# A change to a kernel

A Trainium2 kernel in raw Bass for eight cores. Each change is traced through the code before it is run; then its result is given, and at the end why.

## The inputs

From the reference program:

~~~python
kernel_name = 'mk_seq_postln_d4_jaxref_r8_f7c715'
~~~

The reference program's inputs, by name, type and shape, before any split over the cores:

~~~text
L0_attn_x: float32 [4, 512, 128]
L0_attn_W_in: float32 [128, 512]
L0_attn_b_in: float32 [512]
L0_attn_conv_w: float32 [256, 1, 4]
L0_attn_conv_b: float32 [256]
L0_attn_A: float32 [256, 16]
L0_attn_C: float32 [256, 16]
L0_attn_Dp: float32 [256]
L0_attn_W_out: float32 [256, 128]
L0_attn_b_out: float32 [128]
L0_ffn_router_w: float32 [128, 8]
L0_ffn_router_bias: float32 []
L0_ffn_gate_w: float32 [8, 128, 64]
L0_ffn_up_w: float32 [8, 128, 64]
L0_ffn_down_w: float32 [8, 64, 128]
L0_ffn_s_gate_w: float32 [128, 256]
L0_ffn_s_up_w: float32 [128, 256]
L0_ffn_s_down_w: float32 [256, 128]
L1_attn_w_in: float32 [128, 128]
L1_attn_w_out: float32 [128, 128]
L1_attn_w_gate: float32 [128, 128]
L1_attn_b_gate: float32 [128]
L1_attn_log_decay: float32 [64]
L1_attn_frequency: float32 [64]
L1_attn_coupling: float32 [4, 16, 16]
L1_attn_w_mlp1: float32 [512, 128]
L1_attn_b_mlp1: float32 [512]
L1_attn_w_mlp2: float32 [128, 512]
L1_attn_b_mlp2: float32 [128]
L1_attn_ln1_g: float32 [128]
L1_attn_ln1_b: float32 [128]
L1_attn_ln2_g: float32 [128]
L1_attn_ln2_b: float32 [128]
L1_ffn_W_fc: float32 [512, 128]
L1_ffn_ln_w: float32 [512]
L1_ffn_ln_b: float32 [512]
L1_ffn_W_proj: float32 [128, 512]
L2_attn_wq: float32 [1024, 128]
L2_attn_bq: float32 [1024]
L2_attn_wk: float32 [1024, 128]
L2_attn_bk: float32 [1024]
L2_attn_wv: float32 [1024, 128]
L2_attn_bv: float32 [1024]
L2_attn_wo: float32 [128, 1024]
L2_attn_bo: float32 [128]
L2_ffn_W1: float32 [128, 512]
L2_ffn_b1: float32 [512]
L2_ffn_W2: float32 [512, 128]
L2_ffn_b2: float32 [128]
L3_attn_Wq: float32 [128, 128]
L3_attn_bq: float32 [128]
L3_attn_Wk: float32 [128, 128]
L3_attn_bk: float32 [128]
L3_attn_Wv: float32 [128, 128]
L3_attn_bv: float32 [128]
L3_attn_Wo: float32 [128, 128]
L3_attn_bo: float32 [128]
L3_attn_Wfc: float32 [128, 128]
L3_attn_bfc: float32 [128]
L3_attn_proj: float32 [16, 8]
L3_ffn_Wqkv: float32 [6, 128, 3072]
L3_ffn_q_scale: float32 [6, 64]
L3_ffn_k_scale: float32 [6, 64]
L3_ffn_Wo: float32 [6, 1024, 128]
L3_ffn_ln_g: float32 [6, 128]
L3_ffn_ln_b: float32 [6, 128]
L3_ffn_W1: float32 [6, 128, 682]
L3_ffn_b1: float32 [6, 682]
L3_ffn_W2: float32 [6, 341, 128]
L3_ffn_b2: float32 [6, 128]
~~~

## The kernel

This version passes the check below. Parts that the changes do not touch are left out, as marked.

~~~python
from contextlib import ExitStack, contextmanager
from functools import partial
import numpy as np
import concourse.bass as bass
from concourse import mybir
F32 = mybir.dt.float32
BF16 = mybir.dt.bfloat16
I32 = mybir.dt.int32
ALU = mybir.AluOpType
ACT = mybir.ActivationFunctionType
AX_X = mybir.AxisListType.X
ds = bass.ds
P = 128
CORES, BATCHES = 8, 4
SHARED = CORES // BATCHES
B, L, D = 1, 512, 128
NT = L // P
LN_EPS = 1e-5
BANKS, BANK = 8, 512
FIRST_SEMAPHORES, END_SEMAPHORES = (110, 182), 256
MASKED = -1e30
LARGEST = 3e38
class Signals:
    def __init__(self, nc, ctx, stage, names, first, end):
        self.nums = []
        self.of = {}
        for i, n in enumerate(names.split()):
            assert first + i < end
            s = ctx.enter_context(nc.semaphore(f"{stage}_{n}", num=first + i))
            self.nums.append(s.num)
            self.of[n] = s
    def __getitem__(self, name):
        return self.of[name]
STAGES = ("rec", "moe", "eig", "tern", "att", "mlp", "rf", "lay")
@contextmanager
def stage(nc, name, signals):
    turn = STAGES.index(name) % 2
    first, end = FIRST_SEMAPHORES[turn], (*FIRST_SEMAPHORES, END_SEMAPHORES)[turn + 1]
    with ExitStack() as ctx:
        s = Signals(nc, ctx, name, signals, first, end)
        with nc.Block(no_gpsimd_drain=True) as block:
            yield block, s
        used = range(min(s.nums), max(s.nums) + 1)
        if name == STAGES[-1]:
            nc.all_engine_barrier(sems_to_clear=used)
        else:
            nc.gpsimd.sem_clear(used)
NORM_SIGNALS = " sum_ready stats_ready moments_ready eps_added rstd_ready"
class NormBuffers:
    def __init__(self, sb):
        self.r = sb("norm_sum", [P, NT, D])
        self.stats = sb("norm_stats", [P, NT, 6])
        self.moments = sb("norm_moments", [P, NT, 2])
        self.veps = sb("norm_veps", [P, NT])
        self.rstd = sb("norm_rstd", [P, NT])
WARM_START, WARM_MIX, WARM_CHECK, WARM_EXPERTS, WARM_NORM, WARM_GATE, WARM_LAYERS = 9, 2, 4, 16, 8, 18, 12
WARM_ROOTS, WARM_BARRIER, WARM_TERNARY, WARM_FEATURES, WARM_COPY = (6, 2), 3, 14, 10, 3
SOFT_EXPERTS, SOFT_RELU = 2, 1
ROOTS = ((0, NT - 2), (NT - 2, NT))
def vector_moments(e, s, nb, value, round_=0):
    for t in range(NT):
        e.wait_ge(s["sum_ready"], NT * round_ + t + 1)
        e.bn_stats(nb.stats[:, t], value(t)).then_inc(s["stats_ready"], 1)
    for t in range(NT):
        e.wait_ge(s["stats_ready"], NT * round_ + t + 1)
        e.bn_aggr(nb.moments[:, t], nb.stats[:, t]).then_inc(s["moments_ready"], 1)
def pool_rstd(e, s, nb, half, eps=LN_EPS, round_=0, scale=1.0):
    for i, (first, end) in enumerate(ROOTS):
        tiles, n = slice(first, end), len(ROOTS) * round_ + i + 1
        e.wait_ge(s["moments_ready"], NT * round_ + end)
        e.tensor_scalar(nb.veps[:, tiles], nb.moments[:, tiles, 1], scale, eps, ALU.mult, ALU.add).then_inc(s["eps_added"], 1)
        e.wait_ge(s["eps_added"], n)
        e.tensor_tensor(nb.rstd[:, tiles], nb.veps[:, tiles], half.to_broadcast([P, end - first]), ALU.pow).then_inc(s["rstd_ready"], 1)
def vector_normalize(e, s, nb, value, out, round_=0, signal=None):
    for i, (first, end) in enumerate(ROOTS):
        e.wait_ge(s["rstd_ready"], len(ROOTS) * round_ + i + 1)
        for t in range(first, end):
            normed = e.tensor_scalar(out(t), value(t), nb.moments[:, t, 0:1], nb.rstd[:, t:t + 1], ALU.subtract, ALU.mult)
            if signal is not None:
                normed.then_inc(s[signal], 1)
E0 = 256
NS = 16
TAPS = 4
SCAN_STEPS = 8
NEWTON_STEPS = 7
CHECKED = NEWTON_STEPS - 2
NEWTON_TOLERANCE = 4e-6
ROWS = 32
PARTS0 = P // ROWS
STEPS0 = L // PARTS0
EC = E0 // P
def recurrence_stage(nc, ps, x_dram, xT_dram, x_all, W, C, CE, half, nb, next_xT, zeros, eg, ternary, ident_bf, mask_bf):
    with ExitStack() as ctx:
        sbl = lambda n, shape, dtype=F32: ctx.enter_context(nc.sbuf_tensor(n, shape, dtype))
        xT = sbl("r_xT", [P, TAPS - 1 + L])
        mixed = sbl("r_mixed", [P, EC, TAPS, ROWS])
        mix = sbl("r_mix", [P, TAPS * ROWS])
        tap_bias = sbl("r_tap_bias", [P, EC, TAPS])
# ... lines 99 to 125 left out
        with stage(nc, "rec", names) as (block, s):
# ... lines 127 to 139 left out
            def _(e):
                def project(c):
                    e.matmul(ps[3 + c][:], W["L0_W_in"][:, c * P:(c + 1) * P], xT[:, TAPS - 1:], start=True, stop=True).then_inc(s["xp_psum"], 1)
                def gate(c, i):
                    half = slice(L // 2 * i, L // 2 * (i + 1))
                    mm = e.matmul(ps[6 + c][:, half], W["L0_W_in"][:, E0 + c * P:E0 + (c + 1) * P], xT[:, TAPS - 1:][:, half],
# ... lines 146 to 148 left out
                def convolve(first, end):
                    for n in range(first, end):
# ... lines 151 to 156 left out
                def bring_down(k):
# ... lines 158 to 162 left out
                    end = h[:, STEPS0:] if k == 0 else step[:, STEPS0 - 1:]
                    e.matmul(starts, down[:], end, start=(k == 0), stop=True, skip_group_check=True).then_inc(s["start_ready"], 1)
                e.wait_ge(s["zeros_ready"], 1)
                keep_warm(e, zeros, ps[7], WARM_START)
# ... lines 167 to 172 left out
                keep_warm(e, zeros, ps[7], WARM_MIX)
# ... lines 174 to 181 left out
                for j in range(PARTS0):
                    first = 0 if j == 0 else TAPS - 1
                    for c in range(EC):
                        mm = e.matmul(u[ROWS * j:ROWS * (j + 1)], W["L0_A"][:, ROWS * c:ROWS * (c + 1)], bias[:, c, first:first + STEPS0],
# ... lines 186 to 209 left out
                keep_warm(e, zeros, ps[6], WARM_CHECK)
# ... lines 211 to 230 left out
            def _(e):
# ... lines 232 to 237 left out
                e.tensor_tensor(mixed[:], W["L0_A"].rearrange("p (c n) -> p c n", n=ROWS).unsqueeze(2).to_broadcast(all_taps),
                                W["L0_conv_w"].rearrange("p (c k) -> p c k", k=TAPS).unsqueeze(3).to_broadcast(all_taps),
# ... lines 240 to 283 left out
            def _(e):
# ... lines 285 to 290 left out
                e.preload_act_table_set("sigmoid_and_others")
                e.wait_ge(s["w_loaded"], 16)
                e.activation(powers.mag[:], W["L1_log_decay"], ACT.Sigmoid).then_inc(s["mag_ready"], 1)
                e.preload_act_table_set("trig_and_small")
# ... lines 295 to 300 left out
                for k in range(NEWTON_STEPS):
# ... lines 302 to 312 left out
                    elif k == CHECKED:
                        e.wait_ge(s["residual_ready"], CHECKED + 1)
                        e.activation(spare[:], residual[:], ACT.Square, scale=1.0 / NEWTON_TOLERANCE, accum_out=norm2[:]).then_inc(s["norm2_ready"], 1)
# ... lines 316 to 339 left out
                e.preload_act_table_set("exp_and_others")
                scalar_copy_next(e, s, next_xT, (ps[1], ps[2]))
            @block.gpsimd
            def _(e):
# ... lines 344 to 347 left out
                per_tap = lambda column: column.unsqueeze(2).to_broadcast([P, EC, TAPS])
# ... lines 349 to 352 left out
                e.tensor_copy(bias[:, :, TAPS:], bias[:, :, TAPS - 1:TAPS].to_broadcast([P, EC, STEPS0 - 1])).then_inc(s["bias_ready"], 1)
# ... lines 354 to 360 left out
                for c in range(EC):
                    e.tensor_tensor(diagonal[:, c], C["ident"].unsqueeze(1).to_broadcast(square_taps),
                                    taps[:, c].unsqueeze(2).to_broadcast(square_taps), ALU.mult).then_inc(s["diagonal_ready"], 1)
# ... lines 364 to 366 left out
                e.tensor_tensor(xb[:], x_all[:], W["L0_b_out"].unsqueeze(1).to_broadcast([P, NT, D]), ALU.add).then_inc(s["xb_ready"], 1)
# ... lines 368 to 370 left out
                pool_rstd(e, s, nb, half)
# ... lines 372 to 386 left out
class PowerBuffers:
    def __init__(self, sb):
        self.phase, self.turns, self.rest, self.half, self.sq, self.sin, self.hold = (
            sb(f"pow_{k}", [P, CH]) for k in ("phase", "turns", "rest", "half", "sq", "sin", "hold"))
# ... lines 391 to 407 left out
def scalar_sines(e, s, b):
    e.wait_ge(s["rest_ready"], 1)
    e.activation(b.sin[:], b.rest[:], ACT.Sin).then_inc(s["sines_ready"], 1)
    e.activation(b.half[:], b.rest[:], ACT.Sin, scale=0.5).then_inc(s["sines_ready"], 1)
    e.preload_act_table_set("sigmoid_and_others")
def vector_decay(e, s, W, b, eg):
# ... lines 414 to 416 left out
    e.tensor_copy(eg.decay[:], b.hold[:].unsqueeze(1).to_broadcast([P, NCH, CH]))
def vector_power(e, s, W, b, eg, step):
    if step == 0:
        e.wait_ge(s["sines_ready"], 2)
        e.tensor_tensor(b.sq[:], b.half[:], b.half[:], ALU.mult).then_inc(s["power_step"], 1)
# ... lines 422 to 455 left out
def pool_ternary(e, s, W, b):
    then = counted(e, s["ternary_step"])
    for i, name in enumerate(TERNARY):
# ... lines 459 to 484 left out
def scalar_copy_next(e, s, xT, banks, ln=None):
    for i, cols in enumerate((slice(0, (NT - 1) * P), slice((NT - 1) * P, L))):
# ... lines 487 to 489 left out
        else:
            e.activation(xT[:, cols], banks[i][:, cols], ACT.Identity, bias=ln[:, 1:2], scale=ln[:, 0:1])
def vector_finish(e, s, nb, y, x, x_all, relu=False, round_=0, signal=None):
    for step in range(NT + 2):
# ... lines 494 to 504 left out
        if step >= 2:
            t = step - 2
            e.wait_ge(s["stats_ready"], NT * round_ + t + 1)
            e.bn_aggr(nb.moments[:, t], nb.stats[:, t]).then_inc(s["moments_ready"], 1)
    vector_normalize(e, s, nb, lambda t: nb.r[:, t], lambda t: x_all[:, t], round_=round_, signal=signal)
NE, TOPK = 8, 4
# ... lines 511 to 515 left out
def experts_stage(nc, ps, x_all, W, C, half, nb, xT, zeros, ternary, W_later, ident_bf):
    with ExitStack() as ctx:
# ... lines 518 to 541 left out
        bc = lambda ap, shape: ap.to_broadcast(shape)
        with stage(nc, "moe", names) as (block, s):
# ... lines 544 to 600 left out
            def _(e):
                e.wait_ge(s["shifted"], 1)
                e.activation(ex[:], lg[:], ACT.Exp).then_inc(s["exp_ready"], 1)
                e.preload_act_table_set("silu_and_others")
# ... lines 605 to 610 left out
                e.preload_act_table_set("sigmoid_and_others")
                scalar_copy_next(e, s, xT, (ps[0], ps[3]), W["L1_ln1"])
            @block.vector
            def _(e):
# ... lines 615 to 638 left out
                first = bc(C["comes_first"].rearrange("p (i j) -> p i j", j=NE).unsqueeze(1), s4)
                e.tensor_tensor(gt[:], other, own, ALU.is_gt)
                routed(e.tensor_tensor(eq[:], other, own, ALU.is_equal))
                routed(e.tensor_tensor(eq[:], eq[:], first, ALU.mult))
# ... lines 643 to 668 left out
                for t in range(NT):
                    e.tensor_scalar(x_all[:, t], nb.r[:, t], nb.moments[:, t, 0:1], own_rstd[:, t:t + 1], ALU.subtract, ALU.mult)
            @block.gpsimd
            def _(e):
                e.tensor_copy(pair_bf[:], C["pair_of_expert"][0:PARTS * NE]).then_inc(s["pair_ready"], 1)
                pool_ternary(e, s, W, ternary)
                pool_rstd(e, s, nb, half, eps=LN_EPS * LN_EPS, scale=1 + LN_EPS)
                e.tensor_scalar(own_eps[:], nb.moments[:, :, 1], LN_EPS, None, ALU.add).then_inc(s["own_eps"], 1)
                e.wait_ge(s["own_eps"], 1)
                e.tensor_tensor(own_rstd[:], own_eps[:], half.to_broadcast([P, NT]), ALU.pow).then_inc(s["own_rstd"], 1)
def eigen_stage(nc, ps, x_all, W, C, half, nb, xT, zeros, eg):
    with ExitStack() as ctx:
# ... lines 681 to 690 left out
        HALF_L, HALF_N, HALF_T = L // 2, NCH // 2, NT // 2
        wide = [P, HALF_N, CH]
        bc = lambda ap: ap.unsqueeze(1).to_broadcast(wide)
# ... lines 694 to 697 left out
        tiles = lambda i: slice(HALF_T * i, HALF_T * (i + 1))
# ... lines 699 to 702 left out
        with stage(nc, "eig", names) as (block, s):
            @block.tensor
            def _(e):
                for i in range(2):
                    for which, name in enumerate(("L1_w_in", "L1_w_in_swapped")):
# ... lines 708 to 717 left out
                for i in range(2):
                    for k, part in enumerate((z, z2)):
# ... lines 720 to 723 left out
                    mm.then_inc(s["h_psum"], 1)
                keep_warm(e, zeros, ps[0], WARM_GATE)
                tensor_turn(e, lambda t: xn[:, t], ps[0], C["ident"], s["xT_psum"], s["xn_ready"])
                e.wait_ge(s["xT_ready"], 1)
                for c in range(HC):
                    if c >= 2:
                        e.wait_ge(s["mlp_ready"], c - 1)
                    e.matmul(ps[1 + c % 2][:], W["L1_w_mlp1"][:, c * P:(c + 1) * P], xT[:], start=True,
                             stop=True).then_inc(s["mlp_psum"], 1)
                for c, t in contraction_order(HC):
                    if t == 0:
                        e.wait_ge(s["mlp_ready"], c + 1)
                    mm = e.matmul(out[t], hid[:, c, t * P:(t + 1) * P], W["L1_w_mlp2"][:, c * P:(c + 1) * P], start=(c == 0),
                                  stop=(c == HC - 1), skip_group_check=True)
                    if c == HC - 1:
                        mm.then_inc(s["out_psum"], 1)
                tensor_turn_next(e, s, x_all, (ps[0], ps[7]), ps[1], C["ident"], zeros)
            @block.scalar
            def _(e):
                e.wait_ge(s["gate_psum"], 1)
                e.activation(gate[:].rearrange("p t d -> p (t d)"), ps[3][:], ACT.Sigmoid).then_inc(s["gate_ready"], 1)
                e.preload_act_table_set("silu_and_others")
                e.wait_ge(s["xT_psum"], 1)
                ln = W["L1_ln2"]
                e.activation(xT[:], ps[0][:], ACT.Identity, bias=ln[:, 1:2], scale=ln[:, 0:1]).then_inc(s["xT_ready"], 1)
# ... lines 749 to 754 stand in the diff
                e.sem_inc(s["sum_ready"], NT)
                for i in range(2):
                    e.wait_ge(s["beta_psum"], i + 1)
                    e.tensor_tensor(z[:, chunks(i)], chunked(beta(i, 0)), bc(eg.cos[:]), ALU.mult).then_inc(s["turned_in"], 1)
                    e.tensor_tensor(z2[:, chunks(i)], chunked(beta(i, 1)), bc(eg.minus_sin[:]), ALU.mult).then_inc(s["turned_in"], 1)
                    e.wait_ge(s["turned_in"], 2 * (i + 1))
                    e.tensor_tensor(z[:, chunks(i)], z[:, chunks(i)], z2[:, chunks(i)], ALU.add).then_inc(s["z_ready"], 1)
                    e.wait_ge(s["z_ready"], i + 1)
                    e.tensor_tensor_scan(flat(dd[:, chunks(i)])[:, ::-1], flat(eg.decay[:, chunks(i)]), flat(z[:, chunks(i)])[:, ::-1], 0.0,
                                         ALU.mult, ALU.add).then_inc(s["d_ready"], 1)
                for i in range(2):
                    e.wait_ge(s["d_ready"], i + 1)
                    e.tensor_tensor(z[:, chunks(i)], dd[:, chunks(i)], bc(eg.cos[:]), ALU.mult).then_inc(s["c_half"], 1)
                    e.wait_ge(s["c_half"], i + 1)
                    if i == 1:
                        e.tensor_tensor(z[:, HALF_N:HALF_N + 1, 0], chunked(beta(0, 0))[:, HALF_N - 1:, CH - 1], z[:, HALF_N:HALF_N + 1, 0], ALU.add)
                    first = z[:, HALF_N * i + 1:HALF_N * (i + 1), 0]
                    e.tensor_tensor(first, chunked(beta(i, 0))[:, 0:HALF_N - 1, CH - 1], first, ALU.add).then_inc(s["cos_ready"], 1)
                for i in range(2):
                    e.wait_ge(s["swap2_psum"], i + 1)
                    e.tensor_tensor(z2[:, chunks(i)], chunked(swapped(i)), bc(eg.sin[:]), ALU.mult).then_inc(s["sin_ready"], 1)
                e.wait_ge(s["gate_ready"], 1)
                for i in range(2):
                    e.wait_ge(s["h_psum"], i + 1)
                    half_gate = gate[:, tiles(i)].rearrange("p t d -> p (t d)")
                    e.tensor_tensor(half_gate, half_gate, joined(i), ALU.mult).then_inc(s["gated"], 1)
                    e.wait_ge(s["gated"], i + 1)
                    e.tensor_tensor(x1[:, tiles(i)], gate[:, tiles(i)], x_all[:, tiles(i)], ALU.add).then_inc(s["x1_ready"], 1)
# ... lines 783 to 785 left out
                    for t in range(HALF_T * i, HALF_T * (i + 1)):
                        e.wait_ge(s["stats_ready"], t + 1)
                        e.bn_aggr(nb.moments[:, t], nb.stats[:, t]).then_inc(s["moments_ready"], 1)
# ... lines 789 to 795 left out
            def _(e):
                e.tensor_tensor(xb[:], x_all[:], W["L1_b_mlp2"].unsqueeze(1).to_broadcast([P, NT, D]), ALU.add).then_inc(s["xb_ready"], 1)
                for r in range(2):
                    pool_rstd(e, s, nb, half, round_=r)
def ternary_stage(nc, ps, x_all, W, C, half, nb, xT, zeros):
    HC = HID3 // P
    with ExitStack() as ctx:
        sbl = lambda n, shape: ctx.enter_context(nc.sbuf_tensor(n, shape, F32))
        h = sbl("ter_h", [P, NT, HID3])
        hT = sbl("ter_hT", [P, HC, L])
        names = "h_psum h_normed hT_psum hT_ready" + BATCH_SIGNALS + NEXT_SIGNALS
        with stage(nc, "tern", names) as (block, s):
            @block.tensor
            def _(e):
                for t in range(NT):
                    e.matmul(ps[1 + t][:], xT[:, t * P:(t + 1) * P], W["L1f_W_fc"], start=True,
                             stop=True).then_inc(s["h_psum"], 1)
                keep_warm(e, zeros, ps[0], WARM_TERNARY)
                for c in range(HC):
                    if c >= 2:
                        e.wait_ge(s["hT_ready"], c - 1)
                    tensor_turn(e, lambda t: h[:, t, c * P:(c + 1) * P], ps[5 + c % 2], C["ident"], s["hT_psum"], s["h_normed"])
                for c, t in contraction_order(HC):
                    if t == 0:
                        e.wait_ge(s["hT_ready"], c + 1)
                    mm = e.matmul(ps[1 + t][:, 0:D], hT[:, c, t * P:(t + 1) * P], W["L1f_W_proj"][:, c * P:(c + 1) * P],
                                  start=(c == 0), stop=(c == HC - 1), skip_group_check=True)
                    if c == HC - 1:
                        mm.then_inc(s["out_psum"], 1)
# ... lines 825 to 831 stand in the diff
                for c in range(HC):
                    e.wait_ge(s["hT_psum"], c + 1)
                    e.activation(hT[:, c], ps[5 + c % 2][:], ACT.Identity, bias=W["L1f_ln_b"][:, c:c + 1],
                                 scale=W["L1f_ln_w"][:, c:c + 1]).then_inc(s["hT_ready"], 1)
                scalar_copy_next(e, s, xT, (ps[0], ps[5]))
            @block.vector
            def _(e):
                vector_moments(e, s, nb, lambda t: h[:, t])
                vector_normalize(e, s, nb, lambda t: h[:, t], lambda t: h[:, t], signal="h_normed")
                e.wait_ge(s["h_normed"], NT)
                vector_finish(e, s, nb, lambda t: ps[1 + t][:, 0:D], lambda t: x_all[:, t], x_all, round_=1, signal="x_normed")
            @block.gpsimd
            def _(e):
                pool_rstd(e, s, nb, half)
                pool_rstd(e, s, nb, half, round_=1)
H4, DK4 = 16, 64
PAIRS4 = H4 // 2
SCALE4 = DK4 ** -0.5
QUADS4 = PAIRS4 // 2
STEPS4 = ((0, (0, 1)), (1, (0, 1)), (2, (0,)), (2, (1,)), (3, (0,)), (3, (1,)))
PLACES4 = (0, 4, 8, 10, 12, 14)
PROB_BUFFERS, TURNED_BUFFERS = 8, 8
PER_QUAD = {"S": 6, "M": 6, "R": 6, "T": 12, "E": 12, "D": 12, "C": 12, "V": 4, "O": 2}
ORDER4 = {
    "tensor":
        ("q_even 0", "V-8", "T-19", "S-6", "T-18", "y0 -2", "S-5", "T-17", "k_odd 0", "y3 -2", "T-16", "V-7", "T-15", "y2 -2",
# ... lines 858 to 879 left out
def causal_stage(nc, ps, x_all, W, C, half, nb, xT, zeros, banks, ident_bf, mask_bf, prefetch):
# ... lines 881 to 886 left out
    for engine in ("scalar", "vector", "gpsimd"):
# ... lines 888 to 898 left out
    with ExitStack() as ctx:
# ... lines 900 to 910 left out
        with stage(nc, "att", names) as (block, s):
# ... lines 912 to 954 left out
            def divide(e, u):
                p, i = divmod(u, 2)
                e.wait_ge(s["rsum_ready"], p + 1)
                for n in range(len(step_of(p)[2])):
                    to, part = place(p, i, n), prob[:, u % PROB_BUFFERS, head_cols(p, n)]
                    if e is nc.scalar:
                        done = e.activation(part, part, ACT.Copy, scale=rs[:, to:to + 1])
# ... lines 962 to 991 left out
            def _(e):
# ... lines 993 to 1002 left out
                def scores(p):
# ... lines 1004 to 1012 left out
                    for n, pair in enumerate(pairs):
# ... lines 1014 to 1069 left out
            def _(e):
                def exponentials(u):
# ... lines 1072 to 1075 left out
                    for n in range(len(step_of(p)[2])):
                        to = place(p, i, n)
                        act = e.activation(prob[:, u % PROB_BUFFERS, head_cols(p, n)], S(p, i)[:, head_cols(p, n)], ACT.Exp, bias=nmx[:, to:to + 1],
                                           scale=SCALE4, accum_out=sm[:, to:to + 1])
# ... lines 1080 to 1092 left out
            def _(e):
                def take(item):
# ... lines 1095 to 1101 left out
                    which, odd = HALVES.index(what) // 2, HALVES.index(what) % 2
# ... lines 1103 to 1140 left out
            def _(e):
                e.tensor_tensor(xb[:], x_all[:], W["L2_bo"].unsqueeze(1).to_broadcast([P, NT, D]), ALU.add).then_inc(s["xb_ready"], 1)
# ... lines 1143 to 1149 left out
                pool_rstd(e, s, nb, half)
HID5 = 512
def relu_stage(nc, ps, x_all, W, C, half, nb, xT, zeros):
    HC = HID5 // P
    with ExitStack() as ctx:
# ... lines 1155 to 1158 left out
        with stage(nc, "mlp", names) as (block, s):
# ... lines 1160 to 1186 left out
            def _(e):
                e.tensor_tensor(xb[:], x_all[:], W["L2f_b2"].unsqueeze(1).to_broadcast([P, NT, D]), ALU.add).then_inc(s["xb_ready"], 1)
                pool_rstd(e, s, nb, half)
# ... lines 1190 to 1194 left out
def features_stage(nc, ps, x_all, W, C, half, nb, xT, zeros, second, x_win, x_in):
    HF = FEATS // P
    with ExitStack() as ctx:
# ... lines 1198 to 1216 left out
        with stage(nc, "rf", names) as (block, s):
# ... lines 1218 to 1222 left out
            def _(e):
# ... lines 1224 to 1275 left out
                e.wait_ge(s["o_ready"], 2)
                tensor_turn(e, lambda t: o[:, t], ps[0], C["ident"], s["oT_psum"])
                keep_warm(e, zeros, ps[6], WARM_COPY)
                e.wait_ge(s["oT_ready"], 1)
                e.matmul(ps[1][:], W["L3_Wo"], oT[:], start=True, stop=True).then_inc(s["h_psum"], 1)
                keep_warm(e, zeros, ps[6], WARM_COPY)
                e.wait_ge(s["hT_ready"], 1)
                for t in range(NT):
                    e.matmul(out[t], hT[:, t * P:(t + 1) * P], W["L3_Wfc"], start=False, stop=True, skip_group_check=True).then_inc(s["out_psum"], 1)
                keep_warm(e, zeros, ps[0], WARM_LAYERS)
            @block.scalar
            def _(e):
                for n, w in enumerate((1, 0)):
                    e.wait_ge(s["t_ready"], n + 1)
                    e.activation(sq[:, w], t_[:, w], ACT.Square).then_inc(s["sq_ready"], 1)
                e.wait_ge(s["v_psum"], 1)
                e.activation(v1[:, :, 0:D], ps[3][:].rearrange("p (t d) -> p t d", d=D), ACT.Copy).then_inc(s["v_ready"], 1)
                for n in range(4):
                    w, j = parts[n]
                    e.wait_ge(s["less_max"], n + 1)
                    x = f[:, w, 2 * j:2 * j + 2]
                    e.activation(x, x, ACT.Exp).then_inc(s["exp_ready"], 1)
                for m in range(HF):
                    e.wait_ge(s["fT_psum"], m + 1)
                    e.activation(fT[:, m], ps[4 + m][:], ACT.Copy).then_inc(s["fT_ready"], 1)
                e.wait_ge(s["oT_psum"], 1)
# ... lines 1302 to 1307 stand in the diff
                for n, (w, name) in enumerate(((1, "k"), (0, "q"))):
                    e.wait_ge(s["proj_psum"], n + 1)
                    e.tensor_scalar(t_[:, w], ps[1 + w][:], W[f"L3_b{name}"], DN6, ALU.add, ALU.mult).then_inc(s["t_ready"], 1)
                def maxima(n, w):
                    for j in range(2):
                        e.wait_ge(s["td_psum"], 2 * n + j + 1)
                        e.tensor_reduce(mx[:, w, 2 * H6 * j:2 * H6 * (j + 1)], heads(td(w, j)[:]), AX_X,
                                        ALU.max).then_inc(s["max_ready"], 1)
                    e.wait_ge(s["diag_psum"], n + 1)
                    e.tensor_scalar(dg[:, w], diag(w)[:, 0:NT * H6], 0.5, None, ALU.mult).then_inc(s["diag_ready"], 1)
                def subtract(n):
                    w, j = parts[n]
                    cols = slice(2 * H6 * j, 2 * H6 * (j + 1))
                    e.wait_ge(s["offset_ready"], 2 - w)
                    e.tensor_tensor(f[:, w, 2 * j:2 * j + 2].rearrange("p t (h m) -> p (t h) m", m=M6), heads(td(w, j)[:]),
                                    less[:, w, cols].unsqueeze(2).to_broadcast(wide), ALU.subtract).then_inc(s["less_max"], 1)
                def finish(n):
                    w, j = parts[n]
                    x = f[:, w, 2 * j:2 * j + 2]
                    e.wait_ge(s["exp_ready"], n + 1)
                    e.tensor_scalar(x, x, EPS6, RATIO6, ALU.add, ALU.mult).then_inc(s["f_ready"], 1)
                maxima(0, 1)
                e.wait_ge(s["max_ready"], 2)
                e.tensor_reduce(kmx[:], mx[:, 1].rearrange("p (t h) -> p h t", h=H6), AX_X, ALU.max).then_inc(s["ktok_ready"], 1)
                e.wait_ge(s["kT_psum"], 1)
                e.tensor_reduce(kall[:], ps[1][0:H6, 0:P], AX_X, ALU.max).then_inc(s["kall_ready"], 1)
# ... lines 1334 to 1337 left out
                e.tensor_tensor(less[:, 1].rearrange("p (t h) -> p t h", h=H6), ps[1][:, P:P + H6].unsqueeze(1).to_broadcast([P, NT, H6]),
# ... lines 1339 to 1360 left out
                for j in range(2):
                    r = ps[6 + j][:, 0:2 * WK].rearrange("p (t k) -> p t k", k=WK)
                    e.wait_ge(s["den_ready"], j + 1)
                    for t in range(2):
                        i = e.tensor_tensor(o[:, 2 * j + t].rearrange("p (h d) -> p h d", d=DH6),
                                            r[:, t, 0:D].rearrange("p (h d) -> p h d", d=DH6),
                                            den[:, 2 * j + t].unsqueeze(2).to_broadcast([P, H6, DH6]), ALU.mult)
# ... lines 1368 to 1373 left out
                e.copy_predicated(flat(x_win[:]), second[:].to_broadcast([P, LW]), flat(x_all[:, NT - WT:])).then_inc(s["chosen"], 1)
# ... lines 1375 to 1377 left out
            def _(e):
                pool_rstd(e, s, nb, half)
# ... lines 1380 to 1383 left out
WIN = 32
# ... lines 1385 to 1387 left out
QK_SCALE = 8.0
# ... lines 1389 to 1407 left out
class LayerBuffers:
    def __init__(self, nc, ctx, first_weights):
# ... lines 1410 to 1432 left out
        self.seed = sbl("lay_seed", [P, 2 * H7])
# ... lines 1434 to 1448 left out
        self.moments = sbl("lay_moments", [P, 2])
        self.veps = sbl("lay_veps", [P, 1])
        self.rstd = sbl("lay_rstd", [P, 1])
    def w(self, layer, name):
        return self.weights[layer % WEIGHT_BUFFERS][:, self.at[name]]
ORDER = {
# ... lines 1455 to 1457 left out
    "scalar":
        ("v1 -1", "qT0 -2", "kT1 -2", "seed -1", "qT1 -2", "mlpT -3", "E-4", "v0 -1", "E-3", "gate -3", "oT0 -2", "x 0",
         "oT1 -2", "k0 0", "k1 0", "square_k 0", "q0 0", "q1 0", "weights -2", "square_q 0", "kT0 -1",),
    "vector":
        ("normalize_k -2", "normalize_q -2", "turned_k -1", "squares_k -1", "out -3", "squares_q -1", "moments -3",
         "turned_q -1", "normalize -3", "M-4", "M-3", "R-4", "C-4", "R-3", "C-3", "value -3", "D-4", "D-3", "mlp -3",
         "newton -1", "add_q -1",),
    "gpsimd":
        ("straight_q 1", "bias -1", "table 2", "add_k 1", "rstd 0", "straight_k 2",),
}
UNIT_ITEMS = "SMERTCVD"
HALVED = ("q", "k", "v", "qT", "kT", "oT")
WARM_COLUMNS = 256
WARM_FIRST = {"k0": 8, "kT0": 3, "mlpT": 4, "oT0": 1, "q1": 5, "qT0": 3, "qT1": 5, "v0": 16, "v1": 10, "value": 4}
WARM = {"gate": 2, "k0": 2, "value": 6}
WARM_LAST = {"gate": 2, "k0": 2, "kT0": 5, "mlp": 15, "mlpT": 23, "out": 8, "qT0": 6, "shift": 6}
def work_of(engine):
    for n in range(-2, TILES + 3):
        for item in ORDER[engine]:
            if item[0] in UNIT_ITEMS:
                u = NG * n + int(item[1:])
                if 0 <= u < UNITS7:
                    yield item[0], 0, u
            else:
                what, d = item.split()
# ... lines 1483 to 1488 stand in the diff
             "log_ready seed_ready step0_ready step1_ready rnorm_ready normed_k normed_q s_psum max_ready shifted prob_ready sum_ready rsum_ready probT_psum probT_ready "
             "v_psum divided own0 own1 next0 next1 xg_ready xgb_ready stats_ready moments_ready "
             "eps_added rstd_ready table_ready early0 early1 later0 later1 "
             "whole_ready whole_stats whole_moments whole_eps whole_rstd whole_normed stored")
    heads = lambda ap: ap.rearrange("p (h d) -> p h d", d=DK7)
    part_of = {"q": slice(0, INNER7), "k": slice(INNER7, 2 * INNER7)}
    heads_of = {"q": slice(0, H7), "k": slice(H7, 2 * H7)}
    SLOT = {}
# ... lines 1497 to 1503 stand in the diff
    loads_of = lambda layer: (layer + layer % 2) // 2
    OWN, NEXT = 16 * (2 * WINDOWS - 1) * 2, 16 * 2
    with stage(nc, "lay", names) as (block, s):
        S = lambda u, odd: ps[2 + 2 * (u % 2) + odd]
        def both(u, cols):
            return banks[:, 2 + 2 * (u % 2):4 + 2 * (u % 2), cols].rearrange("p o (j k) -> p o j k", j=GP)
        def bank(slot):
            return ps[(0, 1, 7)[SLOT[slot] % 3]]
        def read_signal(slot):
            return s[f"slot{SLOT[slot] % 3}_read"]
        waited = {}
        def is_news(e, name, value):
            news = value > waited.get((e.engine, name), 0)
            if news:
                waited[e.engine, name] = value
            return news
        def wait_free(e, slot):
            if is_news(e, SLOT[slot] % 3, SLOT[slot] // 3):
                e.wait_ge(read_signal(slot), SLOT[slot] // 3)
        def wait_full(e, slot):
            if is_news(e, "full", SLOT[slot] + 1):
                e.wait_ge(s["slot_full"], SLOT[slot] + 1)
        def wait_read(e, slot):
            if is_news(e, SLOT[slot] % 3, SLOT[slot] // 3 + 1):
                e.wait_ge(read_signal(slot), SLOT[slot] // 3 + 1)
# ... lines 1529 to 1563 left out
        def straight(e, what, n):
# ... lines 1565 to 1570 left out
            cos = lb.table[:, layer % 2, 0 if what == "q" else 2, at(n)].unsqueeze(1).to_broadcast([P, H7, DK7])
            e.tensor_tensor(heads(lb.qk[:, part_of[what]]), heads(lb.raw[:, n % RAW_BUFFERS, part_of[what]]), cos, ALU.mult).then_inc(s[f"straight_ready_{what}"], 1)
        def turned(e, what, n):
# ... lines 1574 to 1579 left out
            for hf in range(2):
                to, of = slice(32 * hf, 32 * hf + 32), slice(32 - 32 * hf, 64 - 32 * hf)
                sin = lb.table[:, layer_of(n) % 2, 1 if what == "q" else 3, at(n), to].unsqueeze(1).to_broadcast([P, H7, DK7 // 2])
# ... lines 1583 to 1588 left out
        def normalize_heads(e, what, n):
# ... lines 1590 to 1592 left out
            e.tensor_tensor(qk, qk, lb.rn[:, n % QK_BUFFERS, heads_of[what]].unsqueeze(2).to_broadcast([P, H7, DK7]), ALU.mult).then_inc(s[f"normed_{what}"], 1)
# ... lines 1594 to 1617 left out
        def _(e):
# ... lines 1619 to 1625 left out
            def fill(slot):
# ... lines 1627 to 1634 left out
                elif what in ("q", "k", "v"):
                    c = 2 * "qkv".index(what) + i
# ... lines 1637 to 1684 left out
            def scores(u):
# ... lines 1686 to 1697 left out
                for j in range(GP):
                    for w in range(WINDOWS):
                        queries = slice(WIN * w, WIN * (w + 1))
                        first = at(n) * P + WIN * w
                        for odd in range(2):
                            r = slice(DK7 * odd, DK7 * (odd + 1))
                            mm = e.matmul(S(u, odd)[queries, j * KEYS7:(j + 1) * KEYS7], lb.qT[r, GP * g + j, n % 2, queries],
                                          lb.kT[r, GP * g + j, first:first + KEYS7], start=False, stop=True, skip_group_check=True)
# ... lines 1706 to 1732 left out
            for slot in work_of("tensor"):
# ... lines 1734 to 1739 left out
        def _(e):
            def take(slot):
# ... lines 1742 to 1749 left out
                elif what in ("q", "k"):
                    if n >= RAW_BUFFERS and TAKEN[what, i, n] < TAKEN[what, 1 - i, n]:
# ... lines 1752 to 1757 left out
                elif what == "mlpT":
                    e.activation(lb.xgT[:], src[:, 0:P], ACT.Identity, bias=W(n, "ln")[:, 1:2], scale=W(n, "ln")[:, 0:1]).then_inc(read_signal(slot), 1)
            def gelu(n):
                slot = ("gate", 0, n)
                e.preload_act_table_set("gelu_and_others")
# ... lines 1763 to 1768 left out
                e.preload_act_table_set("natural_log_exp_and_others")
            def exponentials(u):
                e.wait_ge(s["shifted"], u + 1)
                if u >= 2:
                    e.wait_ge(s["probT_psum"], u - 1)
                    e.wait_ge(s["sum_ready"], u - 1)
                e.activation(lb.prob[:, u % 2].rearrange("p j o k -> p (j o k)"), lb.scores[:, u % 2].rearrange("p j o k -> p (j o k)"), ACT.Exp,
                             scale=QK_SCALE).then_inc(s["prob_ready"], 1)
            def seed(n):
                e.wait_ge(s["norm2_ready_k"], n + 1)
                e.wait_ge(s["norm2_ready_q"], n + 1)
                e.activation(lb.ln[:], lb.norm2[:, n % QK_BUFFERS], ACT.Ln).then_inc(s["log_ready"], 1)
                e.wait_ge(s["log_ready"], n + 1)
                if n >= 1:
                    e.wait_ge(s["rnorm_ready"], n)
                e.activation(lb.seed[:], lb.ln[:], ACT.Exp, scale=-0.5).then_inc(s["seed_ready"], 1)
            def load(layer, early):
                cols = slice(0, EARLY_WIDTH) if early else slice(EARLY_WIDTH, LAYER_WIDTH)
                e.dma_start(lb.weights[layer % 2][:, cols], layers_dram[layer][:, cols]).then_inc(s[f"{'early' if early else 'later'}{layer % 2}"], 16)
            def weights(n):
                layer = layer_of(n)
                if layer >= 1 and layer + 1 < DEPTH:
                    wait_read(e, ("mlp", 0, n - WT))
                    load(layer + 1, False)
                if layer + 2 < DEPTH:
                    wait_full(e, max(((what, i, n) for what in "qkv" for i in range(2)), key=SLOT.get))
                    e.wait_ge(s["table_ready"], 4 * (layer + 1))
# ... lines 1796 to 1803 stand in the diff
                elif what == "weights":
                    if at(n) == WT - 1:
                        weights(n)
                elif what == "gate":
                    gelu(n)
                elif what == "seed":
                    seed(n)
                elif what.startswith("square"):
                    square(e, what[-1], n)
                else:
                    take(slot)
        @block.vector
        def _(e):
            def squares(what, n):
                e.wait_ge(s[f"sq_ready_{what}"], n + 1)
                e.tensor_reduce(lb.ss[:, n % QK_BUFFERS, heads_of[what]], heads(lb.sq[:, part_of[what]]), AX_X, ALU.add).then_inc(s[f"squares_ready_{what}"], 1)
                e.wait_ge(s[f"squares_ready_{what}"], n + 1)
                e.tensor_scalar(lb.norm2[:, n % QK_BUFFERS, heads_of[what]], lb.ss[:, n % QK_BUFFERS, heads_of[what]], 1e-24, None,
                                ALU.max).then_inc(s[f"norm2_ready_{what}"], 1)
            def newton(n):
                k = n % QK_BUFFERS
                e.wait_ge(s["seed_ready"], n + 1)
                e.scalar_tensor_tensor(lb.step[:, 0], lb.seed[:], -0.5, lb.norm2[:, k], ALU.mult, ALU.mult).then_inc(s["step0_ready"], 1)
                e.wait_ge(s["step0_ready"], n + 1)
                e.tensor_tensor(lb.step[:, 1], lb.step[:, 0], lb.seed[:], ALU.mult).then_inc(s["step1_ready"], 1)
                e.wait_ge(s["step1_ready"], n + 1)
                e.scalar_tensor_tensor(lb.rn[:, k], lb.step[:, 1], 1.5, lb.seed[:], ALU.add, ALU.mult).then_inc(s["rnorm_ready"], 1)
            def moments(n):
# ... lines 1832 to 1835 left out
                e.bn_aggr(lb.moments[:], lb.stats[:]).then_inc(s["moments_ready"], 1)
            def normalize(n):
                slot = ("shift", 0, n)
                e.wait_ge(s["rstd_ready"], n + 1)
                if n >= 1:
                    wait_full(e, ("mlpT", 0, n - 1))
                e.tensor_scalar(lb.xs[:], bank(slot)[:, 0:D], lb.moments[:, 0:1], lb.rstd[:], ALU.subtract, ALU.mult).then_inc(read_signal(slot), 1)
# ... lines 1843 to 1868 left out
            def whole(t):
# ... lines 1870 to 1873 left out
                e.bn_aggr(nb.moments[:, t], nb.stats[:, t]).then_inc(s["whole_moments"], 1)
            def whole_normalize(t):
                e.wait_ge(s["whole_rstd"], t + 1)
                e.tensor_scalar(x_win[:, t], nb.r[:, t], nb.moments[:, t, 0:1], nb.rstd[:, t:t + 1], ALU.subtract,
                                ALU.mult).then_inc(s["whole_normed"], 1)
            def maxima(u):
# ... lines 1880 to 1885 left out
                e.tensor_tensor(lb.scores[:, u % 2].rearrange("p j o k -> p o j k"), scores,
                                lb.mx[:, u % 4].unsqueeze(3).to_broadcast([P, 2, GP, KEYS7]), ALU.subtract).then_inc(s["shifted"], 1)
# ... lines 1888 to 1892 left out
            def divide(u):
# ... lines 1894 to 1897 left out
                e.tensor_tensor(lb.o[:, u % 2].rearrange("p j o d -> p o j d"), both(u, slice(GP * KEYS7, 2 * GP * KEYS7)),
                                lb.rs[:, u % 4].rearrange("p j o -> p o j").unsqueeze(3).to_broadcast([P, 2, GP, DK7]), ALU.mult).then_inc(s["divided"], 1)
# ... lines 1900 to 1902 left out
            e.tensor_copy(lb.ident[:], C["ident"]).then_inc(s["masks_ready"], 1)
            e.tensor_copy(lb.mask[:].rearrange("p m k -> p (m k)"), late["band_masks"]).then_inc(s["masks_ready"], 1)
            for i in range(2):
                e.memset(lb.blocks[DK7 * i:DK7 * i + WIN, 0, 0], 0.0).then_inc(s["zeroed"], 1)
            own = {"straight": straight, "turned": turned, "add": rotate, "normalize": normalize_heads}
            for slot in work_of("vector"):
                what, i, n = slot
                if what in UNIT_ITEMS:
                    {"M": maxima, "C": partial(copy_turned, e), "R": sums, "D": divide}[what](n)
                elif what[:-2] in own:
                    own[what[:-2]](e, what[-1], n)
                elif what[:-2] == "squares":
                    squares(what[-1], n)
                elif what in ("moments", "normalize", "newton"):
                    {"moments": moments, "normalize": normalize, "newton": newton}[what](n)
                else:
                    take(slot)
            for t in range(WT):
                whole_normalize(t)
        @block.gpsimd
        def _(e):
            def table(layer):
                wait_early(e, layer)
                for i, name in enumerate(("q_scale", "q_scale_rolled", "k_scale", "k_scale_rolled")):
                    plain = late["rope7"][:, i * LW // 2:(i + 1) * LW // 2].rearrange("p (t d) -> p t d", d=DK7)
                    e.tensor_tensor(lb.table[:, layer % 2, i], plain, lb.w(layer, name).unsqueeze(1).to_broadcast([P, WT, DK7]),
                                    ALU.mult).then_inc(s["table_ready"], 1)
            def rstd(n):
                e.wait_ge(s["moments_ready"], n + 1)
                e.tensor_scalar(lb.veps[:], lb.moments[:, 1:2], LN_EPS, None, ALU.add).then_inc(s["eps_added"], 1)
                e.wait_ge(s["eps_added"], n + 1)
                e.tensor_tensor(lb.rstd[:], lb.veps[:], half, ALU.pow).then_inc(s["rstd_ready"], 1)
            def bias(n):
                e.wait_ge(s["xg_ready"], n + 1)
                if n >= 2:
                    wait_read(e, ("mlp", 0, n - 2))
                e.tensor_tensor(lb.xgb[:, n % 2], lb.xg[:, n % 2], W(n, "b2"), ALU.add).then_inc(s["xgb_ready"], 1)
            for what, i, n in work_of("gpsimd"):
                if what == "table":
                    if at(n) == 0:
                        table(layer_of(n))
                elif what in ("rstd", "bias"):
                    {"rstd": rstd, "bias": bias}[what](n)
                else:
                    {"add": partial(rotate, e), "turned": partial(turned, e), "straight": partial(straight, e), "square": partial(square, e),
                     "normalize": partial(normalize_heads, e)}[what[:-2]](what[-1], n)
            for t in range(WT):
                e.wait_ge(s["whole_moments"], t + 1)
                e.tensor_scalar(nb.veps[:, t:t + 1], nb.moments[:, t, 1:2], LN_EPS, None, ALU.add).then_inc(s["whole_eps"], 1)
                e.wait_ge(s["whole_eps"], t + 1)
                e.tensor_tensor(nb.rstd[:, t:t + 1], nb.veps[:, t:t + 1], half, ALU.pow).then_inc(s["whole_rstd"], 1)
class Packed:
    def __init__(self, nc, ctx, name, layout, dram, first=()):
        self.width = sum(w for _, w in layout)
        self.all = ctx.enter_context(nc.sbuf_tensor(name + "_sb", [P, self.width], F32))
        self.dram = dram
        self.at = {}
        self.ends = []
        o = 0
        for n, w in layout:
            self.at[n] = (o, w)
            o += w
            if n in first:
# ... lines 1966 to 1974 left out
def build(nc, a, layouts):
    with ExitStack() as ctx:
# ... lines 1977 to 1982 left out
        nb = NormBuffers(sb)
        half = C["minus_half"]
# ... lines 1985 to 1989 left out
        with ExitStack() as early:
# ... lines 1991 to 1996 left out
            with ExitStack() as first:
                sbf = lambda n, shape, dtype=F32: first.enter_context(nc.sbuf_tensor(n, shape, dtype))
                W = Packed(nc, first, "weights", layouts["weights"], a["weights"], first=("L1_frequency", "L0_W_in", "L0_b_out"))
                eg, ternary = Eigen(sbf), TernaryBuffers(sbf)
                recurrence_stage(nc, ps, a["L0_attn_x"], a["L0_attn_xT"], x_all, W, C, CE, half, nb, xT, zeros, eg, ternary, ident_bf, mask_bf)
                args = (nc, ps, x_all, W, CC, half, nb, xT, zeros)
# ... lines 2003 to 2005 left out
            args = (nc, ps, x_all, W_later, CC, half, nb, xT, zeros)
# ... lines 2007 to 2010 left out
        layers_stage(nc, ps, banks, x_win, x_in, C, late, half, LayerBuffers(nc, ctx, first_weights), a["layers"], nb, a["out"])
def host_layouts(v, window):
# ... lines 2013 to 2023 left out
    add = lambda n, w: weights.append((n, np.ascontiguousarray(w, dtype=np.float32)))
    A = np.asarray(v["L0_attn_A"])
# ... lines 2026 to 2073 left out
    for w in "qk":
        wt, bt = np.asarray(v[f"L2_attn_w{w}"]), np.asarray(v[f"L2_attn_b{w}"])
        for odd, name in enumerate(("even", "odd")):
# ... lines 2077 to 2118 left out
    for odd, name in enumerate(("even", "odd")):
# ... lines 2120 to 2132 left out
    first = np.where((np.arange(P)[:, None] < WIN) & (np.arange(KEYS7)[None] < WIN), MASKED, band)
    addl("band_masks", np.concatenate([np.tile(first, (1, GP)), np.tile(band, (1, GP))], 1))
# ... lines 2135 to 2170 left out
def kernel(**v):
# ... lines 2172 to 2187 left out
    for batch in range(BATCHES):
        first, second = (results[SHARED * batch + part]["out"] for part in range(SHARED))
        out[batch, :LW] = first
        out[batch, LW:] = second[2 * LW - L:]
    return out
~~~

## The check

Each version is built for the chip and then run in the instruction-level simulator with its race detector on. The run must end, and the outputs must be finite and agree with the reference within bounds. A version can fail by a data race, a semaphore race, a deadlock, NaN or inf, wrong values, a read of memory that it has not written, or a refusal by the build. The simulator fills memory that was never written with NaN and refuses most reads of bytes that still belong to an earlier tile. The race detector takes semaphore waits and drains, with what follows from them, as order. Queue order serves between TensorE's matmuls and transposes, except in the row-tile case below; on another engine it does not order a compute instruction's write after an earlier compute instruction's read, whatever the distance. It also counts as data races, when nothing orders them, two engines on one PSUM bank and 32-partition quadrant, reads included; two matmuls from different row tiles of one tiling mode into one bank and quadrant; and two Pool instructions in which different Q7 cores both read or both write the same 16 partitions, the cores being counted from each operand's start partition. A wait on an engine's compute instruction covers its earlier compute instructions. Most reads of SBUF or PSUM bytes last written under another tensor's name are refused, padding included.

## Change 1, to the kernel above

~~~diff
--- before.py
+++ after.py
@@ -68,6 +68,9 @@
     for i, (first, end) in enumerate(ROOTS):
         tiles, n = slice(first, end), len(ROOTS) * round_ + i + 1
         e.wait_ge(s["moments_ready"], NT * round_ + end)
+        if scale == 1.0:
+            e.scalar_tensor_tensor(nb.rstd[:, tiles], nb.moments[:, tiles, 1], eps, half.to_broadcast([P, end - first]), ALU.add, ALU.pow).then_inc(s["rstd_ready"], 1)
+            continue
         e.tensor_scalar(nb.veps[:, tiles], nb.moments[:, tiles, 1], scale, eps, ALU.mult, ALU.add).then_inc(s["eps_added"], 1)
         e.wait_ge(s["eps_added"], n)
         e.tensor_tensor(nb.rstd[:, tiles], nb.veps[:, tiles], half.to_broadcast([P, end - first]), ALU.pow).then_inc(s["rstd_ready"], 1)
@@ -749,6 +752,7 @@
                 for c in range(HC):
                     e.wait_ge(s["mlp_psum"], c + 1)
                     e.activation(hid[:, c], ps[1 + c % 2][:], ACT.Silu, bias=W["L1_b_mlp1"][:, c:c + 1]).then_inc(s["mlp_ready"], 1)
+                e.preload_act_table_set("gelu_and_others")
                 scalar_copy_next(e, s, xT, (ps[0], ps[7]))
             @block.vector
             def _(e):
@@ -825,7 +829,6 @@
                 tensor_turn_next(e, s, x_all, (ps[0], ps[5]), ps[7], C["ident"], zeros)
             @block.scalar
             def _(e):
-                e.preload_act_table_set("gelu_and_others")
                 for t in range(NT):
                     e.wait_ge(s["h_psum"], t + 1)
                     e.activation(h[:, t], ps[1 + t][:], ACT.Gelu).then_inc(s["sum_ready"], 1)
@@ -1302,6 +1305,7 @@
                 e.activation(oT[:], ps[0][:], ACT.Copy).then_inc(s["oT_ready"], 1)
                 e.wait_ge(s["h_psum"], 1)
                 e.activation(hT[:], ps[1][:], ACT.Identity, bias=W["L3_bo"]).then_inc(s["hT_ready"], 1)
+                e.preload_act_table_set("natural_log_exp_and_others")
             @block.vector
             def _(e):
                 e.memset(v1[:, :, D:], 1.0).then_inc(s["one_ready"], 1)
@@ -1483,6 +1487,11 @@
                 if 0 <= n + int(d) < TILES:
                     half = what[-1] if what[-1] in "01" else ""
                     yield what.removesuffix(half), int(half or 0), n + int(d)
+def scalar_work():
+    work = [*work_of("scalar")]
+    work.remove(("seed", 0, 0))
+    work.insert(work.index(("x", 0, 1)) + 1, ("seed", 0, 0))
+    return work
 def layers_stage(nc, ps, banks, x_win, x_in, C, late, half, lb, layers_dram, nb, out):
     names = ("zeroed masks_ready slot_full slot0_read slot1_read slot2_read first_half_turned sq_ready_k sq_ready_q squares_ready_k squares_ready_q "
              "straight_ready_k straight_ready_q turned_ready_k turned_ready_q rotated_k rotated_q norm2_ready_k norm2_ready_q "
@@ -1497,7 +1506,7 @@
     for slot in work_of("tensor"):
         if slot[0] not in UNIT_ITEMS:
             SLOT[slot] = len(SLOT)
-    TAKEN = {slot: k for k, slot in enumerate(work_of("scalar"))}
+    TAKEN = {slot: k for k, slot in enumerate(scalar_work())}
     layer_of = lambda n: n // WT
     at = lambda n: n % WT
     W = lambda n, name: lb.w(layer_of(n), name)
@@ -1796,8 +1805,7 @@
                     load(layer + 2, True)
             load(1, True)
             load(1, False)
-            e.preload_act_table_set("natural_log_exp_and_others")
-            for slot in work_of("scalar"):
+            for slot in scalar_work():
                 what, i, n = slot
                 if what in UNIT_ITEMS:
                     {"E": exponentials, "C": partial(copy_turned, e)}[what](n)
@@ -1929,9 +1937,7 @@
                                     ALU.mult).then_inc(s["table_ready"], 1)
             def rstd(n):
                 e.wait_ge(s["moments_ready"], n + 1)
-                e.tensor_scalar(lb.veps[:], lb.moments[:, 1:2], LN_EPS, None, ALU.add).then_inc(s["eps_added"], 1)
-                e.wait_ge(s["eps_added"], n + 1)
-                e.tensor_tensor(lb.rstd[:], lb.veps[:], half, ALU.pow).then_inc(s["rstd_ready"], 1)
+                e.scalar_tensor_tensor(lb.rstd[:], lb.moments[:, 1:2], LN_EPS, half, ALU.add, ALU.pow).then_inc(s["rstd_ready"], 1)
             def bias(n):
                 e.wait_ge(s["xg_ready"], n + 1)
                 if n >= 2:
~~~

### Trace

1. The diff, hunk by hunk.
 - `pool_rstd`: for `scale == 1.0`, one Pool `scalar_tensor_tensor` from `nb.moments` to `nb.rstd` replaces two instructions. `nb.veps`, the `eps_added` increment and its self-wait go.
 - `eigen_stage`, scalar: a gelu table preload is added before `scalar_copy_next`.
 - `ternary_stage`, scalar: its opening gelu preload is removed.
 - `features_stage`, scalar: a `natural_log_exp_and_others` preload is added at the end.
 - `scalar_work`: new; ("seed",0,0) moves to just after ("x",0,1).
 - `TAKEN` and the scalar loop now use it; the preload at the start of the layers loop is removed.
 - Layers `rstd(n)`: one instruction in place of two; `lb.veps` and `eps_added` fall out.

2. Is the fused operation the same arithmetic? The vector code has `e.scalar_tensor_tensor(lb.rn[:, k], lb.step[:, 1], 1.5, lb.seed[:], ALU.add, ALU.mult)`, so the order is out, in0, scalar, in1, op0, op1. The new call computes (var + eps) pow half. The old form was (var * 1.0 + eps) pow half, with the same value. Shapes: `nb.moments[:, 0:2, 1]` is [128,2], the broadcast half [128,2], the output [128,2]; in layers all are [128,1].

3. Is it legal on Pool? Operands are in SBUF, so the Trainium skill's bar on GpSimd reaching PSUM is not met. Pool already runs `ALU.pow` in `tensor_tensor` and `ALU.add` in `tensor_scalar`. No printed line runs `scalar_tensor_tensor` on Pool, and the Trainium skill does not say whether that engine has it. This stays a residual risk of a build refusal.

4. Do the `eps_added` counts still agree? In `moe` the call has `scale=1 + LN_EPS`, not 1.0, so the old path runs in round 0 with n = 1, 2 and two increments. Elsewhere no increment and no printed wait remains. The whole-tile tail uses `whole_eps`. No wait is left without its increment.

5. Hazards on `nb.rstd` and `nb.moments`. Pool waits for `moments_ready` at 2 and 4 in round 0, then at 6 and 8. Vector normalizes round 0 after `rstd_ready` 1 and 2, and in the ternary stage only afterwards issues round 1's `bn_aggr`. So the wait at 6 covers Vector's earlier reads of `nb.rstd`, and Vector's rewrite of moments follows `rstd_ready`, which the reading instruction itself now raises. All operands start at partition 0, so each Q7 core stays with its own partitions. Eigen's last vector lines are left out; the Pool call order there is the same two rounds.

6. Layers `rstd(n)`: `moments_ready` n+1 comes after Vector's `normalize(n-1)`, which waited for `rstd_ready` n and read `lb.rstd`. Thus the write at n follows both the older read and the older Pool write. Moments at n+1 come after `normalize(n)`, which waits for the fused read. Closed both ways.

7. The removed self-wait also ordered earlier Pool work before later Pool work. Does `straight_k 2` lose its order after `add_k 1`? Pool's list is straight_q 1, bias -1, table 2, add_k 1, rstd 0, straight_k 2. At n = -1, add_k runs for tile 0 and straight_k for tile 1, while rstd for tile -1 is out of range. The passing kernel therefore ran that pair with no `eps_added` wait between them, so the order there comes from another wait, in left-out lines 1565 to 1570, in a body shared by all n. At middle trips the same body serves. `table` rewriting a buffer is separated from old straight reads by the rotation that consumes them.

8. Stage end: `nc.gpsimd.sem_clear(used)` follows the block. The last Pool increments are `rstd_ready`, and Vector waits for 1 and 2 of each round in `vector_normalize`. No increment is left loose before the clear.

9. Table preloads. In eigen, the Silu activations precede the new preload; what follows is `scalar_copy_next` with Copy. The Trainium skill's ScalarE page says cheap functions such as copy and identity stand in every set. The ternary stage begins with `ACT.Gelu`, the set just loaded. In features, the last activation is Identity and layers begin with copies and squares, then Ln and Exp. A preload carried across a stage is already used: the recurrence ends with `exp_and_others`, and the experts start with Exp. `gelu(n)` still switches and switches back.

10. `scalar_work` by hand. "seed -1" at n = 1 yields ("seed",0,0), since "d" is no digit suffix; "x 0" at n = 1 yields ("x",0,1). Both exist, provided TILES exceeds 1. At n = 1 the scalar order was v1 0, seed 0, v0 0, x 1, k0 1, k1 1, q0 1, q1 1 and so on (the -2 and -3 items are out of range). It becomes v1 0, v0 0, x 1, seed 0, k0 1. The `TAKEN` comparison printed is between two halves of the same q or k tile, whose relative order is unchanged.

11. Can the later seed deadlock? Vector's `newton 0` waits for `seed_ready`, and `normalize_k 0` follows at n = 2. A cycle needs TensorE to wait on tile 0's normalized heads before filling x 1 or v0 0. The tensor list is left out, but its slots use three banks. Suppose kT0 0 stood before x 1: k0, k1, q0, q1 of tile 1 use that x, so the last of them would sit at least five slots past kT0. The slot at kT0+3 needs kT0 read, and Scalar takes kT0 only after q1 ("kT0 -1" is last). That would already hang the passing kernel, so x 1 precedes kT0 0.

12. For v0 0: Scalar takes it before x 1 in both versions. Were it behind kT0 0, with x 1 ahead of kT0, at least two of k0..q1 must also stand before kT0, or later ones block on its bank. Then kT0 lies at x+3 or later, where the bank of x must have been read, which Scalar does after v0. That too would hang the old kernel. Both fills are independent of seed 0.

13. Data hazards from the seed move: seed's `log_ready` wait covered only v1 0 and older work for v0 0 and x 1. Those write other buffers, and the squares it follows are already ordered through `norm2_ready`. `seed(0)` still raises `seed_ready` to 1 before `seed(1)`, so its counts hold.

14. Weighing: no printed line leads to a race, hang or wrong value. The riskiest new access is the fused Pool write of `lb.rstd`, closed by `e.wait_ge(s["moments_ready"], n + 1)` behind Vector's `normalize`. The remaining doubt is the builder's view of the new Pool instruction. The forecast is a pass.

Verdict before the run: it passes the check (chance of passing: 77 in 100).

### Result

The version was refused by the build.

~~~text
ValueError: I-1028: Engine Pool is invalid for TensorScalarPtr instruction. Must be DVE. A scalar_tensor_tensor runs only on the Vector engine (DVE), and the compiler refuses the program. Use nc.vector.scalar_tensor_tensor
  line 2007, in build: recurrence_stage(nc, ps, a["L0_attn_x"], a["L0_attn_xT"], x_all, W, C, CE, half, nb, xT, zeros, eg, ternary, ident_bf, mask_bf)
  line 345, in recurrence_stage: @block.gpsimd
  line 374, in _: pool_rstd(e, s, nb, half)
  line 72, in pool_rstd: e.scalar_tensor_tensor(nb.rstd[:, tiles], nb.moments[:, tiles, 1], eps, half.to_broadcast([P, end - first]), ALU.add, ALU.pow).then_inc(s["rstd_ready"], 1)
~~~

## Trying a fix

Step 3 left this open. I-1028 refuses `e.scalar_tensor_tensor` on Pool at line 72, in `pool_rstd` from line 374; layers `rstd(n)` repeats it. Each repair needs an operation Pool accepts; `tensor_scalar` runs there already and can compute (variance + eps) to the power -0.5 in one instruction.

~~~diff
--- before.py
+++ after.py
@@ -70,5 +70,5 @@
         e.wait_ge(s["moments_ready"], NT * round_ + end)
         if scale == 1.0:
-            e.scalar_tensor_tensor(nb.rstd[:, tiles], nb.moments[:, tiles, 1], eps, half.to_broadcast([P, end - first]), ALU.add, ALU.pow).then_inc(s["rstd_ready"], 1)
+            e.tensor_scalar(nb.rstd[:, tiles], nb.moments[:, tiles, 1], eps, -0.5, ALU.add, ALU.pow).then_inc(s["rstd_ready"], 1)
             continue
         e.tensor_scalar(nb.veps[:, tiles], nb.moments[:, tiles, 1], scale, eps, ALU.mult, ALU.add).then_inc(s["eps_added"], 1)
@@ -1938,5 +1938,5 @@
             def rstd(n):
                 e.wait_ge(s["moments_ready"], n + 1)
-                e.scalar_tensor_tensor(lb.rstd[:], lb.moments[:, 1:2], LN_EPS, half, ALU.add, ALU.pow).then_inc(s["rstd_ready"], 1)
+                e.tensor_scalar(lb.rstd[:], lb.moments[:, 1:2], LN_EPS, -0.5, ALU.add, ALU.pow).then_inc(s["rstd_ready"], 1)
             def bias(n):
                 e.wait_ge(s["xg_ready"], n + 1)
~~~

Both refused calls become `tensor_scalar`, which Pool already issues, with the same operands in SBUF, the same `rstd_ready` counts and no intermediate buffer. The exponent -0.5 replaces the column named `minus_half`. No printed line runs `ALU.pow` in a Pool `tensor_scalar`, so a refusal is possible. The moved seed and the preloads, which the refusal kept from running, may hide a second fault. A pass is likelier. Chance of passing: 77 in 100.

The patched version was refused by the build.

~~~text
AssertionError: tensor_scalar on nc.gpsimd: op0=add and op1=pow must each be one of bypass, add, subtract, mult, max, min, is_equal, is_gt, is_ge, is_le, is_lt, the Pool engine's TENSOR_SCALAR op set (neuron-cc: NCC_IXCG966 "Instruction engine check failed (Pool)"; a bit-vector op pair is a Vector-engine-only form there, NCC_IBIR766). not_equal and the bit-vector ops run on nc.vector.tensor_scalar; divide, pow, mod and abs_max on neither engine's tensor_scalar
  line 2007, in build: recurrence_stage(nc, ps, a["L0_attn_x"], a["L0_attn_xT"], x_all, W, C, CE, half, nb, xT, zeros, eg, ternary, ident_bf, mask_bf)
  line 345, in recurrence_stage: @block.gpsimd
  line 374, in _: pool_rstd(e, s, nb, half)
  line 72, in pool_rstd: e.tensor_scalar(nb.rstd[:, tiles], nb.moments[:, tiles, 1], eps, -0.5, ALU.add, ALU.pow).then_inc(s["rstd_ready"], 1)
~~~

### A second try, on top of the first

The first try named the right fault, but its patch fell short: `scalar_tensor_tensor` is gone, and the replacement breaks another Pool rule. The message, again at line 72 through line 374, admits add in a Pool `tensor_scalar` but not pow, and says that neither engine's `tensor_scalar` runs pow. The same pair stands in layers `rstd(n)`. The passing kernel uses Pool `tensor_tensor` for `ALU.pow`, after a `tensor_scalar` that adds epsilon. A `tensor_tensor` takes one operation, so the sum needs its own instruction, and `eps_added` must order its write before the power's read. With both one-instruction forms refused, the fused lines are themselves the fault. The repair removes the `scale == 1.0` branch and restores the pair in `rstd(n)`; the preload moves, `scalar_work` and the later seed stay.

~~~diff
--- before.py
+++ after.py
@@ -69,7 +69,4 @@
         tiles, n = slice(first, end), len(ROOTS) * round_ + i + 1
         e.wait_ge(s["moments_ready"], NT * round_ + end)
-        if scale == 1.0:
-            e.tensor_scalar(nb.rstd[:, tiles], nb.moments[:, tiles, 1], eps, -0.5, ALU.add, ALU.pow).then_inc(s["rstd_ready"], 1)
-            continue
         e.tensor_scalar(nb.veps[:, tiles], nb.moments[:, tiles, 1], scale, eps, ALU.mult, ALU.add).then_inc(s["eps_added"], 1)
         e.wait_ge(s["eps_added"], n)
@@ -1938,5 +1935,7 @@
             def rstd(n):
                 e.wait_ge(s["moments_ready"], n + 1)
-                e.tensor_scalar(lb.rstd[:], lb.moments[:, 1:2], LN_EPS, -0.5, ALU.add, ALU.pow).then_inc(s["rstd_ready"], 1)
+                e.tensor_scalar(lb.veps[:], lb.moments[:, 1:2], LN_EPS, None, ALU.add).then_inc(s["eps_added"], 1)
+                e.wait_ge(s["eps_added"], n + 1)
+                e.tensor_tensor(lb.rstd[:], lb.veps[:], half, ALU.pow).then_inc(s["rstd_ready"], 1)
             def bias(n):
                 e.wait_ge(s["xg_ready"], n + 1)
~~~

Both places return to the instructions, counts and waits of the passing kernel, so Pool brings no new form: each `eps_added` wait again has its increment. What remains untested is the moved seed and the preloads. `seed(0)` still precedes `seed(1)`, the q and k order in `TAKEN` is unchanged, and Copy follows the moved gelu load. A deadlock or race through the left-out tensor order is the chief risk, and a small one. Chance of passing: 88 in 100.

The patched version passed the check.

The last run confirms the repair: the build accepts both restored pairs, and the whole version passes in the simulator (it was not run on a chip). The patch cures the fault and gives up the one-instruction form in `pool_rstd` and `rstd(n)`, so that part of the change is gone. The preload moves and the later seed stay; they passed together, and no run tested either alone.

## Why change 1 failed

The rules that decide the case come from the two messages. A `scalar_tensor_tensor` belongs to the Vector engine alone, and `pow` is outside the operations that a `tensor_scalar` takes on Pool or on the Vector engine. The kernel before the change kept both: in the printed lines under `@block.gpsimd` and in `pool_rstd`, `tensor_scalar` only multiplied and added, and `ALU.pow` stood in a `tensor_tensor` behind a wait for the sum (`eps_added`, `own_eps` or `whole_eps`). The build stopped at the first `pool_rstd` call each time, so `rstd(n)` in its fused forms was never reached.

On a chip. The build refuses this version, so no program exists and nothing reaches a chip.

The trace in hindsight. Step 3 went wrong. It wrote "No printed line runs `scalar_tensor_tensor` on Pool", which was the deciding clue, and then left it as "a residual risk of a build refusal". That `ALU.pow` and `ALU.add` run on Pool in other instructions was offered in support, but it says nothing of this instruction: legality goes by instruction and engine as well as by ALU operation. The first try took the same step again, with `ALU.pow` moved into a Pool `tensor_scalar`, and was refused in turn.

The printed code pointed the other way. Every printed `scalar_tensor_tensor` in the kernel above stands in `newton`, under `@block.vector`, and both changed `rstd` sites on Pool spent two instructions and a self-wait on what one would do. The Trainium skill's VectorE page names `scalar_tensor_tensor` among the instructions whose operands the back end checks, but that list also holds `tensor_tensor`, which Pool runs, so it does not decide the point. Step 14 gave the first place to an ordering question that was already closed, and the forecast of a pass followed.

Step 4's count of `eps_added` and step 10's place for the moved seed recount correctly, but step 10's list of the old order leaves out `square_k` of tile 1, which stands between k1 1 and q0 1. Step 8 is too broad: Pool's last increment is `own_rstd` in the experts stage and `whole_rstd` in the layers stage, and the layers stage ends with `nc.all_engine_barrier(sems_to_clear=used)` instead of `nc.gpsimd.sem_clear(used)`. Neither slip bears on the refusal. The conclusion of steps 9 to 13, that the preloads and the seed move bring no hang or race, agrees with the last run: the patched version keeps both and passes. The ordering that steps 5 to 7 give for the fused forms was not tested, since the passing patch restores the pairs and their waits.

To carry over. When a change gives an engine an instruction, or an ALU operation in an instruction, that no passing line runs there, check the instruction, the engine and the ALU operation together: Pool runs `ALU.pow` in `tensor_tensor` and `ALU.add` in `tensor_scalar`, yet `scalar_tensor_tensor` is refused there, and so is `ALU.pow` in `tensor_scalar`.
